# A change to a kernel

A Trainium2 kernel in raw Bass. Each change is traced through the code before it is run; then its result is given, and at the end why.

## The inputs

The reference program's inputs, by name, type and shape:

~~~text
L0_attn_x: float32 [4, 1024, 128]
L0_attn_W1: float32 [128, 256]
L0_attn_b1: float32 [256]
L0_attn_W2: float32 [128, 256]
L0_attn_b2: float32 [256]
L0_attn_conv_w: float32 [256, 4]
L0_attn_conv_b: float32 [256]
L0_attn_A_log: float32 [256, 16]
L0_attn_x_proj_w: float32 [256, 96]
L0_attn_dt_proj_w: float32 [64, 256]
L0_attn_dt_proj_b: float32 [256]
L0_attn_D_skip: float32 [256]
L0_attn_Wo: float32 [256, 128]
L0_attn_bo: float32 [128]
L0_ffn_router_w: float32 [8, 128]
L0_ffn_gate_w: float32 [8, 352, 128]
L0_ffn_up_w: float32 [8, 352, 128]
L0_ffn_down_w: float32 [8, 128, 352]
L0_c: float32 [4, 128]
L0_wmod: float32 [128, 768]
~~~

## The kernel

This version passes the check below. Parts that the changes do not touch are left out, as marked.

~~~python
from contextlib import ExitStack
import concourse.bass as bass
from concourse import mybir
fp32 = mybir.dt.float32
int32 = mybir.dt.int32
ALU = mybir.AluOpType
ACT = mybir.ActivationFunctionType
AX = mybir.AxisListType
ds = bass.ds
P = 128
BATCH, SEQ, HID = 4, 1024, 128
MLP, NSTATE, DTRANK, CONVK = 256, 16, 64, 4
EXPERTS, INTER, TOPK = 8, 352, 2
NTOK = BATCH * SEQ
HALVES = MLP // P
BANK = 512
CH = SEQ // P
SEG = SEQ // BANK
SEGS = NTOK // BANK
CS = BANK // P
STEPS = SEGS * NSTATE
LN_EPS = 1e-5
PROJ = DTRANK + 2 * NSTATE
GAPS = 2 * NSTATE
RING, S_SLOTS, DBU_BANKS, DA_SLOTS, C_GROUP, LAG = 6, 3, 3, 6, 4, 3
INNER = [(c * P, min(P, INTER - c * P)) for c in range(-(-INTER // P))]
NIN = len(INNER)
XS_SLOTS = 4
EARLY = BATCH - 1
REGION = NTOK
SPARE_TILES = EXPERTS - 1
FULL_TILES = EARLY * SEQ * TOPK // P - SPARE_TILES
OLD_TILES = EARLY * SEQ * TOPK // P + SPARE_TILES
TILES = NTOK * TOPK // P + SPARE_TILES
REST_TILES = TILES - FULL_TILES
SHARED_TILES, LAST_TILES = FULL_TILES, REST_TILES
KINDS = 2 * EXPERTS
MIX_STEPS = (64, 65, 67, 68, 70, 71)
ROW = HID + 8
# ... lines 40 to 50 left out
def adaln_kernel(nc, xT_d, w1_d, w2_d, wo_d, xproj_d, dtw_d, alog_d, conv_d, cols_d, bo_d, router_d,
# ... lines 52 to 54 left out
    results = nc.dram_tensor("results", (TOPK * NTOK + TILES * P, HID), fp32, kind="Internal").ap()
    ctx = ExitStack()
    with ctx:
# ... lines 58 to 68 left out
        w1c = sb("w1c", [P, CONVK, MLP])
# ... lines 70 to 73 left out
        A = sb("A", [P, HALVES, NSTATE])
# ... lines 75 to 77 left out
        corr_w = sb("corr_w", [32, MLP])
        late = sb("late", [32, CONVK])
        zhalf = sb("zhalf", [P, HALVES])
# ... lines 81 to 92 left out
        before = sb("before", [P, KINDS, KINDS])
        tile_i = sb("tile_i", [P, FULL_TILES], int32)
        tile_f = sb("tile_f", [P, FULL_TILES])
        place_i = sb("place_i", [P, TOPK * CH], int32)
        place_f = sb("place_f", [P, TOPK, CH])
# ... lines 98 to 104 left out
        HALO = CONVK - 1
        stage = [sb(f"stage{k}", [P, BANK]) for k in range(2)]
        xn = [sb(f"xn{k}", [P, BANK]) for k in range(2)]
        hT = [sb(f"hT{k}", [P, HALO + BANK]) for k in range(2)]
        FIRST, CHUNKS = SEG * CS, NTOK // P
        fbn = sb("fbn", [P, CHUNKS, 6])
        fstat = sb("fstat", [P, CHUNKS, 2])
        frs = sb("frs", [P, 5, CHUNKS])
# ... lines 113 to 120 left out
        BT = sb("BT", [P, 2, CS, NSTATE])
# ... lines 122 to 124 left out
        S = sb("S", [P, S_SLOTS, CS, MLP])
# ... lines 126 to 131 left out
        h2r = sb("h2r", [P, TOPK, CH, ROW])
        gateup_w = sb("gateup_w", [P, EXPERTS * 2 * INTER + NIN * P - INTER])
        SW = CS * EXPERTS
# ... lines 135 to 146 left out
        base = sb("base", [P, KINDS + 1])
        row_weight = sb("row_weight", [P, 2 * XS_SLOTS])
        pos = sb("pos", [P, TOPK, CH], int32)
# ... lines 150 to 155 left out
        w1 = ring_all[:, 2 * BANK:2 * BANK + MLP]
        convb = ring_all[:, 4 * BANK:4 * BANK + MLP * CONVK]
        down_w = soft[:, :, :, :].rearrange("p k a t -> p (k a t)").rearrange("p (c m) -> p c m", c=NIN)
        experts_w = gateup_w[:, 0:EXPERTS * 2 * INTER].rearrange("p (e k i) -> p e k i", e=EXPERTS, k=2)
        GATH_SLOTS = 24
        gath = ring_all[:, 0:GATH_SLOTS * TOPK * HID].rearrange("p (q j h) -> p q j h", j=TOPK, h=HID)
        def tiles_of(area, at, count, width=P):
            return area[:, at:at + count * width].rearrange("p (k h) -> p k h", k=count)
        front_all = uT[:, :, :].rearrange("p c m -> p (c m)")
        xs, xsT = tiles_of(front_all, 0, XS_SLOTS, ROW), tiles_of(front_all, (XS_SLOTS + 1) * P, 2)
        ob = tiles_of(xn[0], 0, XS_SLOTS)
# ... lines 167 to 169 left out
        psum = ctx.enter_context(nc.psum_tensor("psum", [P, 8 * BANK], fp32))
        def bank(i, n=1):
            return psum[:, i * BANK:(i + n) * BANK]
        PY = bank(0, 2)
        PYc = PY.rearrange("p (c m) -> p c m", c=CS)
        FB, FA, FT = bank(5), bank(6), bank(7)
        BANKS = {"FB": FB, "FA": FA, "FT": FT}
        def db(k, a):
# ... lines 178 to 183 stand in the diff
        def PG(k):
            return bank(2 + k % 2)
        def PU(k):
            return bank((4, 1)[k % 2])
        def PO(k):
            return bank((5, 0)[k % 2])[:, 0:P]
        PIECES = ["raw", "xn", "u0", "u1", "gate0", "gate1", "uT0", "uT1",
# ... lines 191 to 193 left out
        read = {n: sem(f"{n}_read") for n in PIECES}
# ... lines 195 to 197 left out
        setup = sem("setup")
        siluc_ready, mod_filled, mod_step, a_exp, corr_ready, corr_filled, const_ready = (
            sem(n) for n in ("siluc_ready", "mod_filled", "mod_step", "a_exp", "corr_ready", "corr_filled", "const_ready"))
        stat_filled, stat_read, fstat_ready, tstat_read, tstat_ready, halo_ready, gabo_added, dbias_filled = (
            sem(n) for n in ("stat_filled", "stat_read", "fstat_ready", "tstat_read", "tstat_ready", "halo_ready", "gabo_added",
                             "dbias_filled"))
        flog, fseed, fstep, frs_ready = ([sem(f"{n}{k}") for k in range(2)] for n in ("flog", "fseed", "fstep", "frs_ready"))
# ... lines 205 to 214 left out
        cleared = [sem(f"cleared{f}") for f in range(SEGS)]
# ... lines 216 to 223 left out
        results_loaded = [sem(f"results_loaded{k}") for k in range(GATH_SLOTS // CS)]
        mt_filled, mt_read, stored = (sem(n) for n in ("mt_filled", "mt_read", "stored"))
        ATTN_LOADS = 10
        FRONT = 10
# ... lines 228 to 232 left out
        CONSTS = 9
# ... lines 234 to 240 left out
        def places(gap, window):
            front = window + 2 if gap >= FRONT else window + 1
# ... lines 243 to 260 left out
        def _(sp):
# ... lines 262 to 285 left out
            def load_rows(group_):
                first = group_ * C_GROUP
                sp.wait_ge(c_stored, 16 * (first // NSTATE + 1))
                wait(sp, prod_ready, first - C_GROUP)
# ... lines 290 to 295 left out
            def clear(f, e):
                first, n = e * REGION + f * BANK, CS
                if e == EXPERTS:
                    first, n = EXPERTS * REGION, SPARE_TILES
                sp.dma_start(token_rows[first:first + n * P, :].rearrange("(k p) h -> p k h", p=P),
# ... lines 301 to 303 left out
            for s in range(SEGS):
                if s + 1 < SEGS:
# ... lines 306 to 310 left out
                if s == SEGS - 1:
                    clear(s, EXPERTS)
                    sp.wait_ge(delta_ready, SEGS * HALVES)
# ... lines 314 to 317 left out
                for group_ in range(s * per_seg + 2, (s + 1) * per_seg + 2):
                    if group_ < SEGS * per_seg:
# ... lines 320 to 322 left out
                if s + SEG + 2 < SEGS:
                    load_stage(s + SEG + 2)
            sp.wait_ge(read["dT1"], SEGS)
# ... lines 326 to 328 left out
            def load(t):
                row = sp.value_load(tile_row[0:1, ds(t, 1)], min_val=0, max_val=EXPERTS * REGION + (SPARE_TILES - 1) * P)
                wait(sp, xt_filled, t - XS_SLOTS + 1)
                wait(sp, places_read, 2 * (t - XS_SLOTS + 1))
                sp.dma_start(xs[:, t % XS_SLOTS, :], token_rows[ds(row, P), :]).then_inc(xs_loaded[t % XS_SLOTS], 16)
# ... lines 334 to 343 stand in the diff
            for t in range(TILES):
                if t == FULL_TILES:
                    sp.wait_ge(group[1], GROUP_STEPS[1])
                    for g in range(SEG):
                        sp.wait_ge(written[g], writes(BATCH))
# ... lines 349 to 355 left out
            for h in range(len(MIX_STEPS), SEGS):
                load_results(h)
        @block.gpsimd
        def _(pool):
            nc.gpsimd.memset(zeros[:, 0:HID], 0.0).then_inc(zeroed, 1)
            nc.gpsimd.memset(zeros[:, HID:], float(2 * (TOPK * NTOK + TILES * P))).then_inc(zeroed, 1)
            nc.gpsimd.memset(h2r[:, :, :, HID:], 0.0).then_inc(setup, 1)
            nc.gpsimd.memset(ident[:, :], 0.0).then_inc(setup, 1)
            nc.gpsimd.memset(below[:, :], 1.0).then_inc(setup, 1)
            nc.gpsimd.memset(before[:, :, :], 1.0).then_inc(setup, 1)
            nc.gpsimd.memset(ones[:, :], 1.0).then_inc(setup, 1)
# ... lines 367 to 373 stand in the diff
            nc.gpsimd.affine_select(out=ident[:, :], in_=ident[:, :], compare_op=ALU.not_equal, fill=1.0, base=0,
                                    pattern=[[-1, P]], channel_multiplier=1).then_inc(setup, 1)
            nc.gpsimd.affine_select(out=below[:, :], in_=below[:, :], compare_op=ALU.is_gt, fill=0.0, base=0,
                                    pattern=[[1, P]], channel_multiplier=-1).then_inc(setup, 1)
            nc.gpsimd.affine_select(out=before[:, :, :], in_=before[:, :, :], compare_op=ALU.is_gt, fill=0.0, base=0,
                                    pattern=[[1, KINDS], [-1, KINDS]], channel_multiplier=0).then_inc(setup, 1)
            nc.gpsimd.affine_select(out=late[:, :], in_=late[:, :], compare_op=ALU.is_gt, fill=0.0, base=HALO,
                                    pattern=[[-1, CONVK]], channel_multiplier=-1).then_inc(setup, 1)
            def scatter(f, c, j):
                g = f % SEG
                nc.gpsimd.indirect_dma_start(token_rows,
                                             bass.IndirectOffsetOnAxis(ap=pos[:, j, g * CS + c:g * CS + c + 1], axis=0),
                                             h2r[:, j, g * CS + c, :], None).then_inc(written[g], 16)
            def scatter_ready(f):
                b, g = divmod(f, SEG)
# ... lines 389 to 395 stand in the diff
                pool.wait_ge(places_ready, f + 1)
            def refine(v, rs, seeded, steps, base, done):
                seeded()
                nc.gpsimd.tensor_scalar(rs[1], v, LN_EPS, None, ALU.add).then_inc(steps, 1)
                pool.wait_ge(steps, base + 1)
                nc.gpsimd.tensor_tensor(rs[1], rs[1], rs[0], ALU.mult).then_inc(steps, 1)
                pool.wait_ge(steps, base + 2)
                nc.gpsimd.tensor_tensor(rs[1], rs[1], rs[0], ALU.mult).then_inc(steps, 1)
                pool.wait_ge(steps, base + 3)
                nc.gpsimd.tensor_scalar(rs[1], rs[1], -0.5, 1.5, ALU.mult, ALU.add).then_inc(steps, 1)
                pool.wait_ge(steps, base + 4)
                nc.gpsimd.tensor_tensor(rs[2], rs[1], rs[0], ALU.mult).then_inc(done, 1)
# ... lines 408 to 410 left out
            def add_bias(b):
                pool.wait_ge(stat_filled, SEG * (b + 1))
                nc.gpsimd.tensor_scalar(xT[:, b * SEQ:(b + 1) * SEQ], xT[:, b * SEQ:(b + 1) * SEQ], gabo[:, b:b + 1], None,
                                        ALU.add).then_inc(gabo_added, 1)
            def gap_work(gap, window):
                _, _, tail_ = places(gap, window)
                if window == -1 and gap == 5:
                    add_bias(0)
                if window == -1 and gap in (13, 14, 15):
                    add_bias(gap - 12)
                if window == -1 and gap == 19:
                    refine(fstat[:, FIRST:, 1], [frs[:, i, FIRST:] for i in (1, 2, 3)], lambda: pool.wait_ge(fseed[1], 1),
                           fstep[1], 0, fstep[1])
                    pool.wait_ge(fstep[1], 5)
                    nc.gpsimd.tensor_tensor(frs[:, 4, FIRST:], fstat[:, FIRST:, 0], frs[:, 3, FIRST:], ALU.mult).then_inc(fstep[1], 1)
                    pool.wait_ge(fstep[1], 6)
                    nc.gpsimd.tensor_scalar(frs[:, 4, FIRST:], frs[:, 4, FIRST:], -1.0, None, ALU.mult).then_inc(frs_ready[1], 1)
                if tail_ is not None and gap == 19:
                    tail_refine(tail_)
                f = routed(window)
# ... lines 431 to 434 left out
            def scale_in(k):
                s, n = divmod(k, NSTATE)
                own = pool_chunks(k)
                if own:
                    if n == 0:
                        pool.wait_ge(read["bt"], s + 1)
                        pool.wait_ge(read["dT1"], s + 1)
# ... lines 442 to 451 left out
            for k in range(STEPS):
# ... lines 453 to 456 left out
                if s % SEG == 0:
                    nc.gpsimd.tensor_copy(state[:, n, :], ring[:, k % RING, :, BANK - 1]).then_inc(kept, 1)
# ... lines 459 to 461 left out
                nc.gpsimd.tensor_tensor(ring[:, k % RING], ring[:, k % RING],
                                        Cb[:, group_ % 2, own, :].unsqueeze(1).to_broadcast([P, HALVES, BANK]),
# ... lines 464 to 466 left out
            for t in range(TILES):
                for f, first, step in ((EARLY_SEGS, 1, 2), (EARLY_SEGS + 1, 19, 2)):
                    i, rest = divmod(t - first, step)
                    if rest == 0 and 0 <= i < TOPK * CS:
                        if i == 0:
                            scatter_ready(f)
                        scatter(f, i // TOPK, i % TOPK)
                if t == 5:
                    tail_refine(SEGS - 1)
                pool.wait_ge(places_read, 2 * (t + 1))
                pool.wait_ge(o_read, t + 1)
                nc.gpsimd.indirect_dma_start(results,
# ... lines 479 to 482 left out
        def _(pe):
            def product(out, lhsT, rhs, start=True, stop=True):
                return nc.tensor.matmul(out, lhsT, rhs, start=start, stop=stop)
            def turn(out, block_in, start=True, first=0):
                at = slice(first, first + block_in.shape[0])
                return nc.tensor.matmul(out, block_in, ident[at, at],
                                        is_transpose=True, start=start, stop=True, skip_group_check=True)
            last_read = {"FA": None, "FB": None, "FT": None}
            def fill(name, where, count, work):
                if last_read[where]:
                    pe.wait_ge(*last_read[where])
                work(BANKS[where]).then_inc(filled[name], 1)
                last_read[where] = (read[name], count)
            def turns(name, where, count, area):
                def work(out):
                    for c in range(CS):
                        last = turn(out[:, c * P:(c + 1) * P], area[:, c * P:(c + 1) * P])
# ... lines 500 to 521 stand in the diff
                    tap(f, 1, gap - 23)
                if gap in (2, 5):
                    a = (gap - 2) // 3
                    fill(f"gate{a}", "FA", f + 1,
                         lambda out: product(out, w2[:, a * P:(a + 1) * P], hT[0][:, HALO:HALO + BANK]))
                if gap == 31:
                    pe.wait_ge(read["u1"], f + 1)
                    if last_read["FB"]:
                        pe.wait_ge(*last_read["FB"])
                    product(FB[0:PROJ, :], xproj[:, 0, :], u[:, f % 2, 0, :], True, False)
                if gap == 0:
                    product(FB[0:PROJ, :], xproj[:, 1, :], u[:, f % 2, 1, :], False, True).then_inc(filled["xproj"], 1)
                    last_read["FB"] = (read["xproj"], f + 1)
                if gap in (30, 1):
                    a = int(gap == 1)
                    turns(f"uT{a}", "FA", f + 1, u[:, f % 2, a, :])
            def project(gap, f):
                if gap in (3, 6):
                    a = (gap - 3) // 3
                    fill(f"dt{a}", "FB", f + 1,
                         lambda out: product(out, dtw[:, a * P:(a + 1) * P], xp[0:DTRANK, :]))
                if gap == 9:
                    def work(out):
                        for c in range(CS):
                            last = turn(out[:, c * NSTATE:(c + 1) * NSTATE], xp[DTRANK:DTRANK + NSTATE, c * P:(c + 1) * P],
                                        first=DTRANK)
                        return last
                    fill("bt", "FB", f + 1, work)
                    last_read["FB"] = (delta_ready, HALVES * (f + 1))
                if gap in (24, 26):
                    a = (gap - 24) // 2
                    turns(f"dT{a}", "FB", f + 1, delta[:, f % 2, a, :])
            def tail(gap, f):
                if gap in (8, 10):
# ... lines 556 to 558 left out
                    def work(out):
                        for c in range(CS):
                            last = turn(out[:, c * P:(c + 1) * P], ysb[:, c, a * P:(a + 1) * P])
                        return last
                    fill(f"yT{a}", "FT", f + 1, work)
                if gap == 12:
                    pe.wait_ge(read["yT1"], f + 1)
                    product(FT, wo[:, 0, :], yg[:, 0, :], True, False)
                if gap == 13:
                    product(FT, wo[:, 1, :], yg[:, 1, :], False, True).then_inc(filled["wo"], 1)
                    last_read["FT"] = (read["wo"], f + 1)
                if gap == 15:
                    turns("x1T", "FT", CS * (f + 1), xT[:, cut(f)])
                if gap == 24:
                    turns("hn", "FT", f + 1, xn[1])
                if gap == 27:
                    turns("rows", "FT", f + 1, hT[1][:, HALO:HALO + BANK])
                if gap == 29:
                    def work(out):
                        for c in range(CS):
                            last = product(out[:, c * EXPERTS:(c + 1) * EXPERTS], hT[1][:, HALO + c * P:HALO + (c + 1) * P],
                                           router[:, :])
                        return last
                    fill("logit", "FT", f + 1, work)
            def prefix(f, where):
                width = SW + EXPERTS
                pe.wait_ge(chosen_ready, f + 1)
                def work(out):
                    product(out[:, 0:width], below[:, :], both[:, SW:SW + width], True, False)
                    for j in range(1, CS + 1):
                        at = SW - j * EXPERTS
                        last = product(out[:, 0:width], ones[:, :], both[:, at:at + width], False, j == CS)
                    return last
                fill("prefix", where, f + 1, work)
# ... lines 593 to 598 stand in the diff
                    prefix(call, "FA" if window < SEGS else "FT")
                if inner_ is not None:
                    project(gap, inner_)
                if front_ is not None:
                    front(gap, front_)
            def turn_in(k, a):
# ... lines 605 to 609 left out
                for c in range(CS):
                    if s < SEGS - 1:
                        last = turn(db(k, a)[:, c * P:(c + 1) * P], S[:, k % S_SLOTS, c, a * P:(a + 1) * P])
                    else:
                        last = product(db(k, a)[:, c * P:(c + 1) * P], duT[:, s % 2, c, a * P:(a + 1) * P],
                                       S[:, k % S_SLOTS, c, 0:P])
                last.then_inc(turned_in, 1)
            def add_state(k, a):
                pe.wait_ge(prod_ready, k + 1)
                for c in range(CS):
                    last = turn(PYc[:, c, a * P:(a + 1) * P], ring[:, k % RING, a, c * P:(c + 1) * P], start=False)
                last.then_inc(summed, 1)
# ... lines 622 to 632 left out
            for k in range(6):
                last = product(bank(4)[:, k * BATCH:(k + 1) * BATCH], wmod[:, k, :], siluc[:, :])
            last.then_inc(mod_filled, 1)
            pe.wait_ge(setup, SETUP)
            def raw_turns(f):
                pe.wait_ge(loaded_x[f // SEG], 16)
                if f == SEG + 2:
                    pe.wait_ge(mod_step, MOD_STEPS)
                wait(pe, stat_read, CS * (f - 2) if f >= SEG + 3 else 0)
                for c in range(CS):
                    last = turn(stat_bank(f)[:, c * P:(c + 1) * P], xT[:, f * BANK + c * P:f * BANK + (c + 1) * P])
                last.then_inc(stat_filled, 1)
            for f in range(SEG):
                raw_turns(f)
            pe.wait_ge(corr_ready, HALVES)
            for a in range(HALVES):
                last = turn(FB[0:32, a * P:(a + 1) * P], corr_in[:, a, :])
            last.then_inc(corr_filled, 1)
            pe.wait_ge(mod_step, MOD_STEPS)
            for a in range(HALVES):
                product(FT[:, a * P:(a + 1) * P], ones[:, :], Ddiag[:, a, :])
# ... lines 654 to 667 stand in the diff
                s, n = divmod(k, NSTATE)
                for a in range(HALVES):
                    if k + 1 < STEPS:
                        turn_in(k + 1, a)
                    if n < LAG:
                        if s > 0:
# ... lines 674 to 683 left out
            for gap in range(TAIL_GAP):
                gap_work(gap, SEGS)
            def beside(i):
                gap = TAIL_GAP + i
                gap_work(gap % GAPS, SEGS + gap // GAPS)
            pe.wait_ge(loaded["gateup"], 32)
            pe.wait_ge(group[0], GROUP_STEPS[0])
            def gate_up(k, par):
# ... lines 692 to 694 left out
                for c in range(NIN):
                    last = product(PG(par)[:, c * P:(c + 1) * P], both_w[:, par % 2, c * P:(c + 1) * P], xsT[:, par % 2, :])
                last.then_inc(g_filled, 1)
                wait(pe, inner_ready, k - 1)
                if k == 1:
                    pe.wait_ge(y_out, SEGS)
                for c in range(NIN):
                    last = product(PU(par)[:, c * P:(c + 1) * P], both_w[:, par % 2, INTER + c * P:INTER + (c + 1) * P], xsT[:, par % 2, :])
                last.then_inc(u_filled, 1)
            def down(k, par, e):
                if k == 0:
                    pe.wait_ge(loaded["down"], 16 * NIN)
                pe.wait_ge(inner_ready, k + 1)
                wait(pe, o_read, k - 1)
                for c, (i0, w) in enumerate(INNER):
                    last = product(PO(par), innerT[0:w, par % 2, c * P:(c + 1) * P],
                                   down_w[0:w, c, ds(e * HID, HID)], c == 0, c == NIN - 1)
# ... lines 712 to 718 stand in the diff
                    wait(pe, mt_read, h)
                for c in range(CS):
                    for j in range(TOPK):
                        last = turn(PMX(h)[:, c * P:(c + 1) * P], gath[:, at * CS + c, j, :], start=j == 0)
                last.then_inc(mt_filled, 1)
            def tile(k, par, rnd):
                if k == FULL_TILES:
                    pe.wait_ge(group[1], GROUP_STEPS[1])
                if k + 1 < TILES:
# ... lines 728 to 731 left out
                    turn(PX, xs[:, slot, 0:HID]).then_inc(xt_filled, 1)
# ... lines 733 to 737 left out
            turn(PX, xs[:, 0, 0:HID]).then_inc(xt_filled, 1)
            tile_schedule(pe, tile, beside, combine, 0)
        @block.scalar
        def _(act):
            def modulate(name, where, f, k):
                b = f // SEG
                act.wait_ge(filled[name], f + 1)
                nc.scalar.activation(hT[k][:, HALO:HALO + BANK], BANKS[where], ACT.Identity, scale=mod[:, 3 * k + 1, b:b + 1],
                                     bias=mod[:, 3 * k, b:b + 1]).then_inc(read[name], 1)
            def front(gap, f):
                if gap == 16:
                    wait(act, filled["gate1"], f)
# ... lines 750 to 756 stand in the diff
                    act.wait_ge(frs_ready[int(f >= SEG)], 1)
                    wait(act, filled["xn"], f)
                    source = FA if f >= SEG else stat_bank(f)
                    for c in range(CS):
                        at = slice(f * CS + c, f * CS + c + 1)
                        nc.scalar.activation(xn[0][:, c * P:(c + 1) * P], source[:, c * P:(c + 1) * P], ACT.Identity,
                                             scale=frs[:, 3, at], bias=frs[:, 4, at]).then_inc(read["raw"], 1)
# ... lines 764 to 770 stand in the diff
                    act.wait_ge(filled[f"gate{a}"], f + 1)
                    wait(act, read[f"yT{a}"], f - 2)
                    nc.scalar.activation(gate[:, f % 3, a, :], FA, ACT.Tanh, scale=0.5, bias=b2half[:, a:a + 1]
                                         ).then_inc(read[f"gate{a}"], 1)
                if gap == 2:
                    act.wait_ge(filled["xproj"], f + 1)
                    wait(act, c_stored, 16 * f)
                    nc.scalar.activation(xp[:, :], FB[0:PROJ, :], ACT.Identity, bias=xbias[:, 0:1]).then_inc(read["xproj"], 1)
            def project(gap, f):
                if gap == 12:
                    act.wait_ge(filled["bt"], f + 1)
                    wait(act, scaled_pool, pool_scaled((f - 1) * NSTATE - 1))
                    nc.scalar.copy(BT[:, f % 2].rearrange("p c n -> p (c n)"), FB[:, 0:CS * NSTATE]).then_inc(read["bt"], 1)
                if gap in (5, 8):
# ... lines 785 to 787 left out
                    nc.scalar.activation(ev[:, a, :], FB, ACT.Abs, bias=cols[:, 3, a:a + 1]).then_inc(av_ready, 1)
                    nc.scalar.activation(rv[:, a, :], FB, ACT.Relu, bias=cols[:, 3, a:a + 1]).then_inc(read[f"dt{a}"], 1)
                if gap in (9, 10):
                    a = gap - 9
                    act.wait_ge(av_ready, f * HALVES + a + 1)
                    nc.scalar.activation(ev[:, a, :], ev[:, a, :], ACT.Exp, scale=-1.0).then_inc(e_ready, 1)
                if gap == 18:
                    act.wait_ge(e_ready, (f + 1) * HALVES)
                    nc.scalar.activation(lw[:, :, :], ev[:, :, :], ACT.Ln, bias=1.0).then_inc(lw_ready, 1)
                if gap in (12, 21):
                    a = int(gap == 21)
                    act.wait_ge(read["bt"], f + 1)
                    wait(act, delta_ready, f * HALVES + a)
                    nc.scalar.activation(FB, ev[:, a, :], ACT.Identity, bias=1.0).then_inc(w_ready, 1)
            def tail(gap, f):
                if gap == 18:
                    act.wait_ge(tstat_ready, CS * (f + 1))
                    nc.scalar.activation(trs[:, 0, :], tstat[:, :, 1], ACT.Ln, bias=eps[:, 0:1]).then_inc(tlog, 1)
                if gap == 19:
                    act.wait_ge(tlog, f + 1)
                    nc.scalar.activation(trs[:, 1, :], trs[:, 0, :], ACT.Exp, scale=-0.5).then_inc(tseed, 1)
                if gap == 26:
                    modulate("hn", "FT", f, 1)
                if gap == 28:
# ... lines 812 to 814 left out
                    nc.scalar.copy(h2r[:, :, g * CS:(g + 1) * CS, 0:HID],
                                   FT.rearrange("p (c h) -> p c h", c=CS).unsqueeze(1).to_broadcast([P, TOPK, CS, HID])
                                   ).then_inc(read["rows"], 1)
            def front_seeds(k, step):
                part = slice(0, FIRST) if k == 0 else slice(FIRST, CHUNKS)
                if step == 0:
                    act.wait_ge(fstat_ready, (FIRST, CHUNKS)[k])
                    nc.scalar.activation(frs[:, 0, part], fstat[:, part, 1], ACT.Ln, bias=eps[:, 0:1]).then_inc(flog[k], 1)
                else:
                    act.wait_ge(flog[k], 1)
                    nc.scalar.activation(frs[:, 1, part], frs[:, 0, part], ACT.Exp, scale=-0.5).then_inc(fseed[k], 1)
            def routing(gap, f):
                if gap == 0:
                    act.wait_ge(route, f * ROUTE_STEPS + 2)
                    nc.scalar.activation(FT[:, 2 * SW:3 * SW], FT[:, SW:2 * SW], ACT.Exp).then_inc(prob_exp, 1)
            def gap_work(gap, window):
                front_, inner_, tail_ = places(gap, window)
                if 0 <= window - 2 < SEGS:
                    routing(gap, window - 2)
                if inner_ is not None:
                    project(gap, inner_)
                if tail_ is not None:
# ... lines 837 to 842 stand in the diff
                s, n = divmod(k, NSTATE)
                if n == 0:
                    act.wait_ge(read["bt"], s + 1)
                    act.wait_ge(read["dT1"], s + 1)
                wait(act, turned_in, HALVES * (k - S_SLOTS + 1))
                for c in range(CS - pool_chunks(k)):
                    if s < SEGS - 1:
                        nc.scalar.activation(S[:, k % S_SLOTS, c, :], duT[:, s % 2, c, :], ACT.Identity,
                                             scale=BT[:, s % 2, c, n:n + 1]).then_inc(scaled_act, 1)
                    else:
                        nc.scalar.activation(S[:, k % S_SLOTS, c, 0:P], ident[:, :], ACT.Identity,
                                             scale=BT[:, s % 2, c, n:n + 1]).then_inc(scaled_act, 1)
            def decay(k, a):
# ... lines 856 to 859 left out
                nc.scalar.activation(dA[:, (k * HALVES + a) % DA_SLOTS, :], delta[:, s % 2, a, :], ACT.Exp,
                                     scale=A[:, a, n:n + 1]).then_inc(da_ready, 1)
            act.wait_ge(loaded["c"], 48)
            nc.scalar.activation(siluc[:, :], cT[:, :], ACT.Silu).then_inc(siluc_ready, 1)
            act.wait_ge(mod_step, 2)
            for step in range(2):
                front_seeds(0, step)
# ... lines 867 to 877 stand in the diff
                    decay(k, a)
            for k in range(STEPS):
                s, n = divmod(k, NSTATE)
                if k + 2 < STEPS:
                    scale_in(k + 2)
# ... lines 883 to 886 left out
            for gap in range(TAIL_GAP):
                gap_work(gap, SEGS)
            def beside(i):
                gap = TAIL_GAP + i
                gap_work(gap % GAPS, SEGS + gap // GAPS)
# ... lines 892 to 908 left out
            def combine(h):
                act.wait_ge(mt_read, h + 1)
                cut_ = slice(h * BANK, (h + 1) * BANK)
                act.dma_start(outT_d[:, cut_], xT[:, cut_]).then_inc(stored, 16)
# ... lines 913 to 915 left out
        def _(dve):
            V = nc.vector
            def normalise(f):
                for c in range(CS):
                    V.tensor_scalar(xn[1][:, c * P:(c + 1) * P], FT[:, c * P:(c + 1) * P], tstat[:, c, 0:1], trs[:, 3, c:c + 1],
                                    ALU.subtract, ALU.mult).then_inc(read["x1T"], 1)
            def front(gap, f):
                if gap in (31, 2):
                    a = int(gap == 2)
                    dve.wait_ge(filled[f"uT{a}"], f + 1)
                    V.tensor_scalar(uT[:, :, a * P:(a + 1) * P], FA.rearrange("p (c d) -> p c d", c=CS), 1.0, None, ALU.add
                                    ).then_inc(read[f"uT{a}"], 1)
# ... lines 928 to 991 left out
            def routing(gap, f):
                b, g = divmod(f, SEG)
                cut_ = slice(g * CS, (g + 1) * CS)
# ... lines 995 to 1147 left out
            def gap_work(gap, window):
                front_, inner_, tail_ = places(gap, window)
# ... lines 1150 to 1174 left out
            V.memset(mean_w[:, :], 1.0 / HID).then_inc(mod_step, 1)
            V.memset(eps[:, :], LN_EPS).then_inc(mod_step, 1)
            V.memset(both[:, :], 0.0).then_inc(mod_step, 1)
            V.memset(corr_in[:, :, :], 0.0).then_inc(mod_step, 1)
            dve.wait_ge(setup, SETUP)
            V.tensor_copy(tile_f[:, :], tile_i[:, :]).then_inc(mod_step, 1)
            V.tensor_scalar(tile_128[:, :], tile_i[:, :], float(P), None, ALU.mult).then_inc(mod_step, 1)
            V.tensor_scalar(tile_127[:, :], tile_i[:, 0:NTOK // P], float(P), float(P - 1), ALU.mult, ALU.add).then_inc(mod_step, 1)
            V.memset(region_1[:, :], float(REGION)).then_inc(mod_step, 1)
            for k in range(0, KINDS, EXPERTS):
                V.tensor_scalar(region_f[:, k:k + EXPERTS], tile_i[:, 0:EXPERTS], float(REGION), None, ALU.mult).then_inc(mod_step, 1)
            V.tensor_scalar(starts[:, :], tile_i[:, 0:EXPERTS], float(REGION), None, ALU.mult).then_inc(mod_step, 1)
            V.tensor_copy(place_f[:, :, :], place_i[:, :].rearrange("p (j c) -> p j c", j=TOPK)).then_inc(mod_step, 1)
# ... lines 1188 to 1195 left out
            V.tensor_scalar(mod[:, 1:5:3, :], mod[:, 1:5:3, :], 1.0, None, ALU.add).then_inc(mod_step, 1)
# ... lines 1197 to 1199 left out
            V.scalar_tensor_tensor(gates, gates, -1.0, modt[:, :, :], ALU.add, ALU.mult).then_inc(mod_step, 1)
# ... lines 1201 to 1203 left out
            def raw_stats(f):
                dve.wait_ge(stat_filled, f + 1)
                for c in range(CS):
                    V.bn_stats(fbn[:, f * CS + c, :], stat_bank(f)[:, c * P:(c + 1) * P]).then_inc(stat_read, 1)
                for c in range(CS):
                    dve.wait_ge(stat_read, f * CS + c + 1)
                    V.bn_aggr(fstat[:, f * CS + c, :], fbn[:, f * CS + c, :]).then_inc(fstat_ready, 1)
            for f in range(SEG):
                raw_stats(f)
            dve.wait_ge(loaded["attn"], 16 * ATTN_LOADS)
            for a in range(HALVES):
                V.tensor_scalar(Ddiag[:, a, :], ident[:, :], cols[:, 4, a:a + 1], None, ALU.mult).then_inc(mod_step, 1)
            V.tensor_scalar(b2half[:, :], cols[:, 1, :], 0.5, None, ALU.mult).then_inc(mod_step, 1)
            V.tensor_scalar(xproj[:, :, :], xproj[:, :, :], 0.5, None, ALU.mult).then_inc(mod_step, 1)
            V.tensor_scalar(falling[:, :], tile_i[:, 0:EXPERTS], -1.0, float(EXPERTS), ALU.mult, ALU.add).then_inc(mod_step, 1)
            dve.wait_ge(mod_step, MOD_STEPS)
            for a in range(HALVES):
# ... lines 1221 to 1226 stand in the diff
            V.tensor_tensor(zhalf[:, :], zhalf[:, :], cols[:, 0, :], ALU.mult).then_inc(const_ready, 1)
            dve.wait_ge(const_ready, 3)
            V.tensor_tensor(zhalf[:, :], zhalf[:, :], cols[:, 2, :], ALU.add).then_inc(const_ready, 1)
            dve.wait_ge(const_ready, 4)
            V.tensor_scalar(zhalf[:, :], zhalf[:, :], 0.5, None, ALU.mult).then_inc(const_ready, 1)
            dve.wait_ge(corr_filled, 1)
            V.tensor_copy(corr_w[:, :], FB[0:32, 0:MLP]).then_inc(const_ready, 1)
            dve.wait_ge(a_exp, 1)
            V.tensor_scalar(A[:, :, :], A[:, :, :], -1.0, None, ALU.mult).then_inc(const_ready, 1)
# ... lines 1236 to 1259 stand in the diff
                scan(k, 0)
                gap_work(2 * n, s)
                scan(k, 1)
                gap_work(2 * n + 1, s)
            for gap in range(TAIL_GAP):
                gap_work(gap, SEGS)
            def beside(i):
                gap = TAIL_GAP + i
                gap_work(gap % GAPS, SEGS + gap // GAPS)
            def turned(k, par):
# ... lines 1270 to 1273 left out
                at = k % (2 * XS_SLOTS)
                dve.wait_ge(xs_loaded[slot], 16 * (rnd + 1))
                wait(dve, given[slot], 16 * (rnd - 1))
                V.tensor_copy(row_weight[:, at:at + 1], xs[:, slot, HID + 1:HID + 2]).then_inc(places_read, 1)
                V.tensor_tensor(result_at[:, at:at + 1], xs[:, slot, HID:HID + 1], aside[:, k:k + 1], ALU.min
                                ).then_inc(places_read, 1)
            def tile(k, par, rnd):
                if k + 1 < TILES:
                    turned(k + 1, par + 1)
                if 0 <= k - 2 < TILES:
# ... lines 1284 to 1286 left out
                    at = (k - 2) % (2 * XS_SLOTS)
                    dve.wait_ge(places_read, 2 * (k - 1))
                    V.tensor_scalar(ob[:, slot, :], PO(par), row_weight[:, at:at + 1], None, ALU.mult).then_inc(o_read, 1)
# ... lines 1290 to 1295 left out
            def combine(h):
                cut_ = slice(h * BANK, (h + 1) * BANK)
# ... lines 1298 to 1302 left out
def kernel(**inputs):
# ... lines 1304 to 1308 left out
    at, ff = "L0_attn_", "L0_ffn_"
# ... lines 1310 to 1325 left out
    token_tables, result_tables = (
        [nc.dram_tensor(f"{name}{k}", (n, HID), mb.dt.float32, kind="Internal").ap() for k, n in enumerate(sizes)]
# ... lines 1328 to 1332 left out
~~~

## The check

Each version is built for the chip and then run in the instruction-level simulator with its race detector on. The run must end, and the outputs must be finite and agree with the reference within bounds. A version can fail by a data race, a semaphore race, a deadlock, NaN or inf, wrong values, a read of memory that it has not written, or a refusal by the build. The simulator fills memory that was never written with NaN and refuses most reads of bytes that still belong to an earlier tile.

## Change 1, to the kernel above

~~~diff
--- before.py
+++ after.py
@@ -178,6 +178,10 @@
             return bank(2 + (k * HALVES + a) % DBU_BANKS)
         def stat_bank(f):
             return bank(f if f < SEG else 2 + (f - SEG) % 3)
+        def xn_bank(f):
+            return "FT" if f == 1 else "FA"
+        def u_bank(f, a):
+            return "FT" if f == 1 and a == 1 else "FA"
         PX, PM = bank(6)[:, 0:P], bank(7)
         def PMX(h):
             return bank(6) if h == BATCH * SEG - 1 else PM
@@ -334,10 +338,10 @@
             def load_results(h):
                 at = h % (GATH_SLOTS // CS)
                 wait(sp, mt_filled, h - GATH_SLOTS // CS + 1)
-                for j in range(TOPK):
-                    first = j * NTOK + h * BANK
-                    sp.dma_start(gath[:, at * CS:(at + 1) * CS, j, :],
-                                 results[first:first + BANK, :].rearrange("(c p) h -> p c h", p=P)).then_inc(results_loaded[at], 16)
+                first = h * TOPK * BANK
+                sp.dma_start(gath[:, at * CS:(at + 1) * CS, :, :].rearrange("p c j h -> p (c j h)"),
+                             results[first:first + TOPK * BANK, :].rearrange("(p r) h -> p (r h)", p=P)
+                             ).then_inc(results_loaded[at], 16)
             def results_given(tiles):
                 for k in range(XS_SLOTS):
                     sp.wait_ge(given[k], 16 * len(range(k, tiles, XS_SLOTS)))
@@ -367,7 +371,8 @@
             nc.gpsimd.memset(late[:, :], 1.0).then_inc(setup, 1)
             nc.gpsimd.memset(gateup_w[:, EXPERTS * 2 * INTER:], 0.0).then_inc(setup, 1)
             nc.gpsimd.iota(tile_i[:, :], pattern=[[1, FULL_TILES]], base=0, channel_multiplier=0).then_inc(setup, 1)
-            nc.gpsimd.iota(place_i[:, :], pattern=[[NTOK, TOPK], [P, CH]], base=0, channel_multiplier=1).then_inc(setup, 1)
+            nc.gpsimd.iota(place_i[:, :], pattern=[[1, TOPK], [TOPK * BANK, SEG], [TOPK, CS]], base=0,
+                                channel_multiplier=TOPK * CS).then_inc(setup, 1)
             nc.gpsimd.iota(aside_i[:, :], pattern=[[P, TILES]], base=TOPK * NTOK, channel_multiplier=1).then_inc(setup, 1)
             nc.gpsimd.iota(lane_i[:, :], pattern=[[1, 1]], base=0, channel_multiplier=1).then_inc(setup, 1)
             pool.wait_ge(setup, 11)
@@ -389,7 +394,7 @@
                 cut_ = slice(g * CS, (g + 1) * CS)
                 wait(pool, written[g], writes(b))
                 pool.wait_ge(read["rows"], f + 1)
-                nc.gpsimd.tensor_scalar(h2r[:, :, cut_, HID], place_f[:, :, cut_], float(b * SEQ), None, ALU.add
+                nc.gpsimd.tensor_scalar(h2r[:, :, cut_, HID], place_f[:, :, cut_], float(b * TOPK * SEQ), None, ALU.add
                                         ).then_inc(places_ready, 1)
                 pool.wait_ge(cleared[f], 16 * (EXPERTS + (f == SEGS - 1)))
                 pool.wait_ge(read["prefix"], f + 1)
@@ -500,22 +505,23 @@
                     return last
                 fill(name, where, count, work)
             def tap(f, a, k):
+                where = u_bank(f, a)
                 if k == 0:
-                    pe.wait_ge(*last_read["FA"])
-                last = product(FA, w1c[:, k, a * P:(a + 1) * P], hT[0][:, k:k + BANK], k == 0, k == CONVK - 1)
+                    pe.wait_ge(*last_read[where])
+                last = product(BANKS[where], w1c[:, k, a * P:(a + 1) * P], hT[0][:, k:k + BANK], k == 0, k == CONVK - 1)
                 if k == CONVK - 1:
                     if f % SEG == 0:
-                        last = nc.tensor.matmul(FA[:, 0:CONVK], corr_w[:, a * P:(a + 1) * P], late[:, :],
+                        last = nc.tensor.matmul(BANKS[where][:, 0:CONVK], corr_w[:, a * P:(a + 1) * P], late[:, :],
                                                 start=False, stop=True, skip_group_check=True)
                     last.then_inc(filled[f"u{a}"], 1)
-                    last_read["FA"] = (read[f"u{a}"], f + 1)
+                    last_read[where] = (read[f"u{a}"], f + 1)
             def front(gap, f):
                 if gap == 10 and f >= SEG:
                     pe.wait_ge(staged[f % 2], 16 * (f // 2))
                     turns("raw", "FA", CS * (f + 1), stage[f % 2])
                 if gap == 14:
                     pe.wait_ge(read["raw"], CS * (f + 1))
-                    turns("xn", "FA", f + 1, xn[0])
+                    turns("xn", xn_bank(f), f + 1, xn[0])
                 if 17 <= gap < 21:
                     tap(f, 0, gap - 17)
                 if 23 <= gap < 27:
@@ -593,6 +599,8 @@
             def gap_work(gap, window):
                 front_, inner_, tail_ = places(gap, window)
                 call = routed(window)
+                if window == -1 and 14 <= gap < 27:
+                    front_ = None
                 if tail_ is not None:
                     tail(gap, tail_)
                 if call is not None and gap == 7:
@@ -654,14 +662,22 @@
             for a in range(HALVES):
                 last = product(FT[0:PROJ, MLP:MLP + 1], xproj[:, a, :], ones[:, 0:1], a == 0, a == HALVES - 1)
             last.then_inc(dbias_filled, 1)
-            pe.wait_ge(const_ready, CONSTS)
             pe.wait_ge(loaded["attn"], 16 * ATTN_LOADS)
             for window in (-2, -1):
                 for gap in range(GAPS):
+                    if (window, gap) == (-2, 17):
+                        pe.wait_ge(const_ready, CONSTS)
                     gap_work(gap, window)
-                    if window == -1 and gap in (6, 10):
-                        for f in range(SEG, SEG + 3) if gap == 6 else range(SEG + 3, SEGS):
+                    if (window, gap) == (-2, 21):
+                        for f in range(SEG, SEG + 3):
                             raw_turns(f)
+                    if (window, gap) == (-2, 26):
+                        front(14, 1)
+                    if (window, gap) == (-1, 9):
+                        for f in range(SEG + 3, SEGS):
+                            raw_turns(f)
+                        for beside_ in (17, 18, 19, 20, 23, 24, 25, 26):
+                            front(beside_, 1)
             for a in range(HALVES):
                 turn_in(0, a)
             for k in range(STEPS):
@@ -712,7 +728,7 @@
                 last.then_inc(o_filled, 1)
             def combine(h):
                 at = h % (GATH_SLOTS // CS)
-                pe.wait_ge(results_loaded[at], 16 * TOPK * (h // (GATH_SLOTS // CS) + 1))
+                pe.wait_ge(results_loaded[at], 16 * (h // (GATH_SLOTS // CS) + 1))
                 if h == BATCH * SEG - 1:
                     pe.wait_ge(xt_read, TILES)
                 else:
@@ -750,7 +766,7 @@
                     old = zeros[:, 0:HALO] if f % SEG == 0 else hT[0][:, BANK:HALO + BANK]
                     nc.scalar.copy(hT[0][:, 0:HALO], old).then_inc(halo_ready, 1)
                     act.wait_ge(halo_ready, f + 1)
-                    modulate("xn", "FA", f, 0)
+                    modulate("xn", xn_bank(f), f, 0)
                 if gap == 13:
                     if f >= SEG:
                         act.wait_ge(filled["raw"], f - SEG + 1)
@@ -764,7 +780,7 @@
                 if gap in (22, 28):
                     a = int(gap == 28)
                     act.wait_ge(filled[f"u{a}"], f + 1)
-                    nc.scalar.activation(u[:, f % 2, a, :], FA, ACT.Tanh, scale=0.5, bias=zhalf[:, a:a + 1]
+                    nc.scalar.activation(u[:, f % 2, a, :], BANKS[u_bank(f, a)], ACT.Tanh, scale=0.5, bias=zhalf[:, a:a + 1]
                                          ).then_inc(read[f"u{a}"], 1)
                 if gap in (4, 7):
                     a = int(gap == 7)
@@ -837,6 +853,8 @@
                     tail(gap, tail_)
                 if window == -1 and gap in (18, 19):
                     front_seeds(1, gap - 18)
+                if window == -1 and gap in (13, 16):
+                    front_ = None
                 if front_ is not None:
                     front(gap, front_)
             def scale_in(k):
@@ -867,11 +885,16 @@
             act.wait_ge(loaded["attn"], 16 * ATTN_LOADS)
             nc.scalar.activation(A[:, :, :], A[:, :, :], ACT.Exp).then_inc(a_exp, 1)
             act.wait_ge(mod_step, MOD_STEPS)
-            act.wait_ge(const_ready, CONSTS)
             act.wait_ge(zeroed, 2)
             for window in (-2, -1):
                 for gap in range(GAPS):
+                    if (window, gap) == (-2, 22):
+                        act.wait_ge(const_ready, CONSTS)
                     gap_work(gap, window)
+                    if (window, gap) == (-2, 22):
+                        front(13, 1)
+                    if (window, gap) == (-1, 8):
+                        front(16, 1)
             for k in (0, 1):
                 scale_in(k)
                 for a in range(HALVES):
@@ -1221,6 +1244,18 @@
                 V.tensor_scalar(corr_in[:, a, 0:CONVK], conv[:, a, :], cols[:, 0, a:a + 1], -1.0, ALU.mult, ALU.mult
                                 ).then_inc(corr_ready, 1)
             V.reduce_sum(zhalf[:, :], conv[:, :, :], AX.X).then_inc(const_ready, 1)
+            rs = [frs[:, i, 0:FIRST] for i in (1, 2, 3)]
+            dve.wait_ge(fseed[0], 1)
+            V.scalar_tensor_tensor(rs[1], fstat[:, 0:FIRST, 1], LN_EPS, rs[0], ALU.add, ALU.mult).then_inc(fstep[0], 1)
+            dve.wait_ge(fstep[0], 1)
+            V.tensor_tensor(rs[1], rs[1], rs[0], ALU.mult).then_inc(fstep[0], 1)
+            dve.wait_ge(fstep[0], 2)
+            V.tensor_scalar(rs[1], rs[1], -0.5, 1.5, ALU.mult, ALU.add).then_inc(fstep[0], 1)
+            dve.wait_ge(fstep[0], 3)
+            V.tensor_tensor(rs[2], rs[1], rs[0], ALU.mult).then_inc(fstep[0], 1)
+            dve.wait_ge(fstep[0], 4)
+            V.scalar_tensor_tensor(frs[:, 4, 0:FIRST], fstat[:, 0:FIRST, 0], -1.0, rs[2], ALU.mult, ALU.mult
+                                   ).then_inc(frs_ready[0], 1)
             V.tensor_tensor(w1c[:, :, :], w1.unsqueeze(1).to_broadcast([P, CONVK, MLP]),
                             convb.rearrange("p (d k) -> p k d", k=CONVK), ALU.mult).then_inc(const_ready, 1)
             dve.wait_ge(const_ready, 2)
@@ -1236,24 +1271,15 @@
             dve.wait_ge(dbias_filled, 1)
             V.tensor_copy(Drow[:, :], FT[:, 0:MLP]).then_inc(const_ready, 1)
             V.tensor_copy(xbias[:, :], FT[0:PROJ, MLP:MLP + 1]).then_inc(const_ready, 1)
-            rs = [frs[:, i, 0:FIRST] for i in (1, 2, 3)]
-            dve.wait_ge(fseed[0], 1)
-            V.scalar_tensor_tensor(rs[1], fstat[:, 0:FIRST, 1], LN_EPS, rs[0], ALU.add, ALU.mult).then_inc(fstep[0], 1)
-            dve.wait_ge(fstep[0], 1)
-            V.tensor_tensor(rs[1], rs[1], rs[0], ALU.mult).then_inc(fstep[0], 1)
-            dve.wait_ge(fstep[0], 2)
-            V.tensor_scalar(rs[1], rs[1], -0.5, 1.5, ALU.mult, ALU.add).then_inc(fstep[0], 1)
-            dve.wait_ge(fstep[0], 3)
-            V.tensor_tensor(rs[2], rs[1], rs[0], ALU.mult).then_inc(fstep[0], 1)
-            dve.wait_ge(fstep[0], 4)
-            V.scalar_tensor_tensor(frs[:, 4, 0:FIRST], fstat[:, 0:FIRST, 0], -1.0, rs[2], ALU.mult, ALU.mult
-                                   ).then_inc(frs_ready[0], 1)
             dve.wait_ge(const_ready, CONSTS)
             for window in (-2, -1):
                 for gap in range(GAPS):
                     gap_work(gap, window)
-                    if window == -1 and gap in (10, 14):
-                        for f in range(SEG, SEG + 3) if gap == 10 else range(SEG + 3, SEGS):
+                    if (window, gap) == (-2, 22):
+                        for f in range(SEG, SEG + 3):
+                            raw_stats(f)
+                    if (window, gap) == (-1, 10):
+                        for f in range(SEG + 3, SEGS):
                             raw_stats(f)
             for k in range(STEPS):
                 s, n = divmod(k, NSTATE)
~~~

### Trace

1. The hunks in order.
- Helpers: `xn_bank` and `u_bank` are added. For f=1 they give "FT" (bank 7) to `xn` and to `u1`; every other f or half stays in "FA" (bank 6).
- `load_results`: one DMA per h replaces two, so `results_loaded` gets 16 rather than 32.
- `place_i` iota: new three-level pattern with channel_multiplier 8.
- `scatter_ready`: the offset becomes `b * TOPK * SEQ`.
- PE `tap`/`front`: the bank, the wait and the `last_read` key follow `where`.
- PE `gap_work`: front work in window -1, gaps 14 to 26, is skipped.
- PE main: the `const_ready` wait moves to (-2,17); `raw_turns` moves to (-2,21) and (-1,9); `front(14, 1)` is called after (-2,26); the f=1 taps are called after (-1,9).
- PE `combine`: the wait becomes 16 per round.
- ACT: banks follow the helpers; gaps 13 and 16 of window -1 are skipped; `front(13, 1)` is called after (-2,22) and `front(16, 1)` after (-1,8); the `const_ready` wait moves to (-2,22).
- DVE: the `rs` chain moves ahead of `w1c`; `raw_stats` moves to (-2,22) and (-1,10).

2. Results layout. SEG=2, CS=4, TOPK=2, BANK=512. The new place is j + 1024g + 2c + 8p, with 2048b added. For token segment h = 2b+g this is 1024h + 8p + 2c + j. The load takes rows from `h * TOPK * BANK` = 1024h and splits them `"(p r) h -> p (r h)"` with r of 0 to 7, so r = 2c + j, which is the order of `"p c j h -> p (c j h)"`. At h=7, p=127, r=7 the row is 8191, below TOPK*NTOK = 8192. The iota yields 2·2·4 = 16 values for the 16 columns of `place_i`, and the (j, c) view reads them with c = 4g+c. The layout closes.

3. Result counts. GATH_SLOTS // CS = 6. h=0 needs 16 on `results_loaded[0]` and h=6 needs 32 on the same slot; one load per h adds 16 each. The second load in a slot waits for `mt_filled` of the first round. Counts agree.

4. DVE reorder. The moved chain needs `fseed[0]`, which ACT gives in `front_seeds(0, 1)` before its wait for attention weights. That needs `fstat_ready` 8, given by `raw_stats(0)` and `raw_stats(1)` earlier on DVE. No cycle. Each dependent step has its `fstep[0]` wait, and `frs[:, 3]` is covered by `dve.wait_ge(fstep[0], 4)` before `frs_ready[0]`. `const_ready` still counts `zhalf`, `w1c`, three `zhalf` steps, `corr_w`, `A`, `Drow`, `xbias`: nine.

5. The later `const_ready` waits. ACT before (-2,22) does `front(13, 0)` and `front(16, 0)`, which use `frs`, `zeros` and `mod`, with `frs_ready[0]`, `zeroed` and `mod_step` waited. The first use of `zhalf` is at gap 22, after the wait. PE gap 14 for f=0 writes bank 6, which the printed setup work does not use. The first tap, which needs `w1c`, stands after the wait at gap 17. Closed.

6. Statistics banks. `raw_turns(2..4)` fills banks 2, 3, 4; f=4 waits for `mod_step` because bank 4 held the modulation product. At (-1,9), f=5, 6, 7 wait `stat_read` 12, 16, 20, so each bank has been read by `bn_stats`. DVE reads f=2..4 at (-2,22), after PE's (-2,21), and f=5..7 at (-1,10), after PE's (-1,9). `add_bias` waits on `stat_filled` 4, 6, 8 and so follows PE's reads of `xT`. Closed.

7. Early `xn` for f=1. ACT `front(13, 1)` waits `filled["xn"]` ≥ 1, so PE has finished reading `xn[0]` for f=0. It reads bank 1 and raises `read["raw"]` to 8. PE `front(14, 1)` waits for 8 and fills FT. `last_read["FT"]` is None, so `fill` waits for nothing; is bank 7 free? Its earlier contents were read by the `Drow` and `xbias` copies, increments 8 and 9 of `const_ready`, and PE waited for 9 at (-2,17). Closed. Then `last_read["FT"] = (read["xn"], 2)`.

8. ACT `front(16, 1)` after (-1,8). `wait(act, filled["gate1"], f)` waits for 1, so PE has finished with f=0's `hT[0]`. The halo copy writes `hT[0][:, 0:HALO]`; after `halo_ready` 2, `modulate` waits `filled["xn"]` ≥ 2, reads FT and overwrites `hT[0][:, HALO:HALO + BANK]`, raising `read["xn"]` to 2. ACT is ordered after PE's old reads. Is the new read by PE ordered after this write?

9. PE after (-1,9) calls `front(17, 1)`, that is `tap(1, 0, 0)`. `where = u_bank(f, a)` is "FA", since a=0. Its only wait is `pe.wait_ge(*last_read[where])`. In the old flow `xn` for f=1 also went to FA, so this entry was (`read["xn"]`, 2) and served as the data wait on `hT[0]`. Now the latest FA users on PE are `uT1` at (-1,1), `gate0` at gap 2 and `gate1` at gap 5, so the entry is (`read["gate1"]`, 1). ACT gives that in `gap_work` at (-1,7), before `front(16, 1)`.

10. Could another PE wait cover it? In (-1,9), `project` fills `bt`, waiting on `last_read["FB"]` = (`read["dt1"]`, 1); ACT issues that inside `gap_work(8, -1)`, which also stands before `front(16, 1)`. `raw_turns(5..7)` waits on `loaded_x` and on `stat_read` up to 20, given by DVE at (-2,22). None of these comes from an ACT instruction after the modulation. The entry (`read["xn"]`, 2) is first waited on at `tap(1, 1, 0)`, whose bank is FT, after all four taps of half 0 have been issued. The products of `tap(1, 0, 0..3)` read `hT[0][:, k:k + BANK]` while the halo copy and `modulate` write the same bytes. The Trainium skill's overview page says engines run in parallel and meet only through semaphores, so nothing orders this pair.

11. Remaining places. `u0` of f=1 stays in FA until ACT's gap 22, and PE's next FA use, `uT0` at gap 30, waits `read["u0"]` ≥ 2. `u1` of f=1 is written to FT only after `read["xn"]` 2 and is read by ACT from FT at gap 28. In window -1 no deadlock appears: ACT's `front(16, 1)` needs only PE's earlier `gate1` and `xn`.

12. Weighing. Layout, counts, constants and statistics close. The one fault is the missing order between ACT's writes of `hT[0]` for f=1 and PE's half-0 taps; the wait moved with the bank to half 1. It exists on every schedule as an unordered pair, and stale values would only follow from it. With the race detector on, a data race in SBUF is the expected first failure.

Verdict before the run: it fails with a data race (chance of passing: 4 in 100).

### Result

The version failed with a data race.

~~~text
RaceCondition: Single-core race (core 0)
READ(hT0) without proper synchronization with prior op WRITE(hT0) which is Activation instruction #24, but this READ is only synchronized with Activation instructions through #23.
Prior Instruction I-9947 : ACT TensorCopy wait:S[gate1_filled]>=1 out=[dt.float32@hT0_set:[[515, 128], [1, 3]]] in=[dt.float32@hT0_set+512:[[515, 128], [1, 3]]]  update:S[halo_ready]++1
Current Instruction I-2994 :  PE Matmult wait:S[gate1_read]>=1 out=[dt.float32@psum_set+3072:[[4096, 128], [1, 512]]] in=[dt.float32@hT0_set:[[515, 128], [1, 512]], dt.float32@w1c_set:[[1024, 128], [1, 128]]] start_tensor_calc=True stop_tensor_calc=False tile_size=(128, 128) tile_position=(0, 0) 
~~~

## Trying a fix

Steps 9 and 10 found this fault. I-2994 is `tap(1, 0, 0)`: it writes `psum_set+3072`, bank 6, waits only for `gate1_read` >= 1, and reads `hT0` unordered after I-9947, the halo copy, Activation instruction #24. A repair can supply `read["xn"]` at 2 before half 0.

~~~diff
--- before.py
+++ after.py
@@ -508,4 +508,5 @@
                 where = u_bank(f, a)
                 if k == 0:
+                    pe.wait_ge(read["xn"], f + 1)
                     pe.wait_ge(*last_read[where])
                 last = product(BANKS[where], w1c[:, k, a * P:(a + 1) * P], hT[0][:, k:k + BANK], k == 0, k == CONVK - 1)
~~~

`modulate` raises `read["xn"]` after waiting for the halo copy, so the count f + 1 covers both writes of `hT[0]` before any tap. For other f the wait repeats one already in `last_read`. No cycle appears: ACT's `front(16, 1)` needs only `xn` and `gate1`, which PE fills before gap 9 of window -1. The remaining risk is a second fault that rests on left-out lines, such as another reader of bank 7 or of `raw_stats` results. Chance of passing: 86 in 100.

The patched version passed the check.

The patched version passed in the simulator; it was not run on a chip. The patch cures the fault and gives up no part of the change. One forecast clause is false: "For other f the wait repeats one already in `last_read`" holds for half 0, but for half 1 the "FA" entry is `(read["u0"], f + 1)`; there half 0's wait already covers it. The same wait before the `front(beside_, 1)` loop would also do.

## Why change 1 failed

In the passing kernel `xn` of segment 1 was filled into "FA", and the single wait in `tap` both freed the bank and ordered the read of `hT[0]` after `modulate`. A wait kept per bank protects the read of an SBUF operand only while the event that it waits for is ordered after the write of that operand. The rule comes from the Trainium skill's overview page: engines run in parallel and are ordered only by semaphores. A chip has the same hazard and could read stale or half-written `hT[0]`; not run.

The trace in hindsight. The forecast was right. Step 9 decided it by tracing the "FA" entry to the very wait that the message prints, and step 10 ruled out PE's other waits. One omission: step 6 says "`add_bias` waits on `stat_filled` 4, 6, 8", which are the waits of batches 1 to 3, whose statistics moved; `SEG * (b + 1)` gives 2 for batch 0, and its conclusion stands. Step 10 takes the ACT line giving `read["dt1"]` partly from left-out lines, as the definition of `a` there is not printed. The trace named no second fault, and none showed. The pass of the patched version bears out, for the simulator, the results layout, the `CONSTS` waits and the moved statistics that steps 2 to 7 closed.

To carry over. When a result moves to another PSUM bank, check whether the wait kept per bank also ordered an SBUF operand. Here the wait on `last_read["FA"]` had also protected `hT[0]`, and that protection went with the `xn` fill to "FT".
